# A change to a kernel

A Trainium2 kernel in Tile for eight cores. Each change is traced through the code before it is run; then its result is given, and at the end why.

## The reference

~~~python
import numpy as np
import jax
import jax.numpy as jnp
def _softmax(x, axis=-1):
    return jax.nn.softmax(x, axis=axis)
def _gelu(x):
    return jax.nn.gelu(x, approximate=True)
def _silu(x):
    return jax.nn.silu(x)
def _sigmoid(x):
    return jax.nn.sigmoid(x)
def _layernorm(x, axis=-1, eps=1e-05):
    m = jnp.mean(x, axis=axis, keepdims=True)
    v = jnp.var(x, axis=axis, keepdims=True)
    return (x - m) / jnp.sqrt(v + eps)
def _scatter_add(tgt, idx, src, axis=0):
    return tgt.at[idx].add(src)
def _segment_sum(src, seg, n):
    return jax.ops.segment_sum(src, seg, n)
kernel_name = 'mk_prb_d1_jaxref_r8_0222c1'
def setup_float32(seed: int=0):
    np.random.seed(seed)
    _w = jnp.asarray
    def _L0_attn_setup():
        import jax, jax.numpy as jnp
        import numpy as np
        D_MODEL = 256
        N_HEADS = 16
        HEAD_DIM = D_MODEL // N_HEADS
        NEG_BIG = -1e+30
        key = jax.random.key(0)
        ks = jax.random.split(key, 9)
        B, T = (2, 256)
        s_in = 1.0 / np.sqrt(D_MODEL)
        s_hd = 1.0 / np.sqrt(D_MODEL)
        return {'q_input': jax.random.normal(ks[0], (B, T, D_MODEL), dtype=jnp.float32), 'Wq': jax.random.normal(ks[1], (D_MODEL, D_MODEL), dtype=jnp.float32) * s_in, 'bq': jnp.zeros((D_MODEL,), dtype=jnp.float32), 'Wk': jax.random.normal(ks[2], (HEAD_DIM, D_MODEL), dtype=jnp.float32) * s_in, 'bk': jnp.zeros((HEAD_DIM,), dtype=jnp.float32), 'Wv': jax.random.normal(ks[3], (HEAD_DIM, D_MODEL), dtype=jnp.float32) * s_in, 'bv': jnp.zeros((HEAD_DIM,), dtype=jnp.float32), 'Wo': jax.random.normal(ks[4], (D_MODEL, D_MODEL), dtype=jnp.float32) * s_hd, 'bo': jnp.zeros((D_MODEL,), dtype=jnp.float32)}
    _L0_attn_in = _L0_attn_setup()
    def _L0_ffn_setup():
        import jax, jax.numpy as jnp
        import numpy as np
        H = 256
        M = 176
        E = 32
        TOPK = 6
        G = 8
        TOPK_G = 4
        SH = 2
        B, S = (1, 128)
        key = jax.random.key(0)
        ks = jax.random.split(key, 9)
        sc = 0.02
        return {'x': jax.random.normal(ks[0], (B, S, H), dtype=jnp.float32), 'w_router': jax.random.normal(ks[1], (H, E), dtype=jnp.float32) * sc, 'corr_bias': jax.random.normal(ks[2], (E,), dtype=jnp.float32) * 0.1, 'gate_w': jax.random.normal(ks[3], (E, H, M), dtype=jnp.float32) * sc, 'up_w': jax.random.normal(ks[4], (E, H, M), dtype=jnp.float32) * sc, 'down_w': jax.random.normal(ks[5], (E, M, H), dtype=jnp.float32) * sc, 'sh_gate_w': jax.random.normal(ks[6], (H, M * SH), dtype=jnp.float32) * sc, 'sh_up_w': jax.random.normal(ks[7], (H, M * SH), dtype=jnp.float32) * sc, 'sh_down_w': jax.random.normal(ks[8], (M * SH, H), dtype=jnp.float32) * sc}
    _L0_ffn_in = _L0_ffn_setup()
    _d = {'L0_attn_q_input': _L0_attn_in['q_input'], 'L0_attn_Wq': _L0_attn_in['Wq'], 'L0_attn_bq': _L0_attn_in['bq'], 'L0_attn_Wk': _L0_attn_in['Wk'], 'L0_attn_bk': _L0_attn_in['bk'], 'L0_attn_Wv': _L0_attn_in['Wv'], 'L0_attn_bv': _L0_attn_in['bv'], 'L0_attn_Wo': _L0_attn_in['Wo'], 'L0_attn_bo': _L0_attn_in['bo'], 'L0_ffn_w_router': _L0_ffn_in['w_router'], 'L0_ffn_corr_bias': _L0_ffn_in['corr_bias'], 'L0_ffn_gate_w': _L0_ffn_in['gate_w'], 'L0_ffn_up_w': _L0_ffn_in['up_w'], 'L0_ffn_down_w': _L0_ffn_in['down_w'], 'L0_ffn_sh_gate_w': _L0_ffn_in['sh_gate_w'], 'L0_ffn_sh_up_w': _L0_ffn_in['sh_up_w'], 'L0_ffn_sh_down_w': _L0_ffn_in['sh_down_w']}
    _x0 = _d['L0_attn_q_input']
    _d['L0_attn_q_input'] = jax.random.normal(jax.random.fold_in(jax.random.key(0), 1), (4, 512, 256), dtype=_x0.dtype)
    del _x0
    return _d
def reference_float32(L0_attn_q_input, L0_attn_Wq, L0_attn_bq, L0_attn_Wk, L0_attn_bk, L0_attn_Wv, L0_attn_bv, L0_attn_Wo, L0_attn_bo, L0_ffn_w_router, L0_ffn_corr_bias, L0_ffn_gate_w, L0_ffn_up_w, L0_ffn_down_w, L0_ffn_sh_gate_w, L0_ffn_sh_up_w, L0_ffn_sh_down_w):
    def _L0_attn_ref(q_input, Wq, bq, Wk, bk, Wv, bv, Wo, bo):
        import jax, jax.numpy as jnp
        import numpy as np
        D_MODEL = 256
        N_HEADS = 16
        HEAD_DIM = D_MODEL // N_HEADS
        NEG_BIG = -1e+30
        B, T, _ = q_input.shape
        scale = 1.0 / np.sqrt(HEAD_DIM)
        q = (q_input @ Wq.T + bq).reshape(B, T, N_HEADS, HEAD_DIM).transpose(0, 2, 1, 3)
        k = q_input @ Wk.T + bk
        v = q_input @ Wv.T + bv
        pos = jnp.arange(T)
        mask = pos[None, :] < pos[:, None]
        scores = jnp.einsum('bhtd,bsd->bhts', q, k) * scale
        scores = jnp.where(mask[None, None, :, :], scores, NEG_BIG)
        attn = jax.nn.softmax(scores, axis=-1)
        row_valid = jnp.any(mask, axis=-1)
        attn = attn * row_valid[None, None, :, None].astype(attn.dtype)
        out = jnp.einsum('bhts,bsd->bhtd', attn, v)
        out = out.transpose(0, 2, 1, 3).reshape(B, T, D_MODEL)
        out = out @ Wo.T + bo
        return out
    def _L0_ffn_ref(x, w_router, corr_bias, gate_w, up_w, down_w, sh_gate_w, sh_up_w, sh_down_w):
        import jax, jax.numpy as jnp
        import numpy as np
        H = 256
        M = 176
        E = 32
        TOPK = 6
        G = 8
        TOPK_G = 4
        SH = 2
        B, S = (1, 128)
        b, s, h = x.shape
        xf = x.reshape(-1, h)
        T = xf.shape[0]
        logits = xf @ w_router
        scores = jax.nn.sigmoid(logits)
        sfc = scores + corr_bias
        grp = sfc.reshape(T, G, E // G)
        top2, _ = jax.lax.top_k(grp, 2)
        group_scores = top2.sum(-1)
        _, gidx = jax.lax.top_k(group_scores, TOPK_G)
        group_mask = jax.nn.one_hot(gidx, G, dtype=jnp.float32).sum(axis=1) > 0
        score_mask = jnp.repeat(group_mask, E // G, axis=1)
        masked = jnp.where(score_mask, sfc, -jnp.inf)
        _, topk_idx = jax.lax.top_k(masked, TOPK)
        topk_w = jnp.take_along_axis(scores, topk_idx, axis=1)
        combine = jnp.zeros((T, E), dtype=x.dtype).at[jnp.arange(T)[:, None], topk_idx].add(topk_w)
        g = jnp.einsum('th,ehm->etm', xf, gate_w)
        u = jnp.einsum('th,ehm->etm', xf, up_w)
        eo = jnp.einsum('etm,emh->eth', jax.nn.silu(g) * u, down_w)
        routed = jnp.einsum('te,eth->th', combine, eo)
        shared = jax.nn.silu(xf @ sh_gate_w) * (xf @ sh_up_w) @ sh_down_w
        return (routed + shared).reshape(b, s, h)
    x = L0_attn_q_input
    xn = _layernorm(x, axis=-1)
    x = x + _L0_attn_ref(xn, L0_attn_Wq, L0_attn_bq, L0_attn_Wk, L0_attn_bk, L0_attn_Wv, L0_attn_bv, L0_attn_Wo, L0_attn_bo) + _L0_ffn_ref(xn, L0_ffn_w_router, L0_ffn_corr_bias, L0_ffn_gate_w, L0_ffn_up_w, L0_ffn_down_w, L0_ffn_sh_gate_w, L0_ffn_sh_up_w, L0_ffn_sh_down_w)
    return x
_drawn_inputs = setup_float32
def setup_float32(seed=0):
    import zlib
    import numpy as np
    out = dict(_drawn_inputs(seed))
    spreads = {'L0_attn_bq': (0.0, 0.594),
     'L0_attn_bk': (0.0, 0.8),
     'L0_attn_bv': (0.0, 0.1),
     'L0_attn_bo': (0.0, 0.1)}
    factors = {'L0_ffn_w_router': 4.273,
     'L0_ffn_corr_bias': 3.63,
     'L0_ffn_gate_w': 3.04,
     'L0_ffn_up_w': 3.011,
     'L0_ffn_down_w': 3.015,
     'L0_ffn_sh_gate_w': 2.975,
     'L0_ffn_sh_up_w': 2.924,
     'L0_ffn_sh_down_w': 2.929}
    for name, (base, spread) in spreads.items():
        noise = np.random.default_rng([zlib.crc32(name.encode()), seed]).standard_normal(out[name].shape)
        drawn = base * np.exp(spread * noise) if base else spread * noise
        out[name] = jnp.asarray(drawn.astype(out[name].dtype))
    for name, factor in factors.items():
        out[name] = (out[name] * factor).astype(out[name].dtype)
    return out
def setup_inputs():
    return {k: jnp.asarray(v).astype(jnp.bfloat16) for k, v in setup_float32(0).items()}
def reference(**inputs):
    out = reference_float32(**{k: v.astype(jnp.float32) for k, v in inputs.items()})
    return jax.tree.map(lambda v: v.astype(jnp.bfloat16), out)
~~~

## The kernel

This version passes the check below.

~~~python
import concourse.bass as bass
import concourse.tile as tile
from concourse import mybir
from concourse.masks import make_identity
BF = mybir.dt.bfloat16
F32 = mybir.dt.float32
ALU = mybir.AluOpType
ACT = mybir.ActivationFunctionType
AX = mybir.AxisListType
T = 512
NT = 4
D = 256
E = 32
EL = 16
M = 176
NH = 8
JG = 11
JR = 2 * JG
JT = JR + 2
SAFE2 = 4900.0
ALL8 = [list(range(8))]
PE, DVE, ACTE, POOL, SP = (mybir.EngineType.PE, mybir.EngineType.DVE, mybir.EngineType.Activation, mybir.EngineType.Pool, mybir.EngineType.SP)
def input_shard_spec():
    b = ("core_a", "core_b")
    return {
        "L0_attn_q_input": (b, None, None),
        "L0_attn_Wq": ("hbm", None),
        "L0_attn_bq": ("hbm",),
        "L0_attn_Wo": (None, "hbm"),
        "L0_ffn_gate_w": ("hbm", None, None),
        "L0_ffn_up_w": ("hbm", None, None),
        "L0_ffn_down_w": ("hbm", None, None),
        "L0_ffn_sh_gate_w": (None, "hbm"),
        "L0_ffn_sh_up_w": (None, "hbm"),
        "L0_ffn_sh_down_w": ("hbm", None),
    }
def kernel(tc, ins, outs):
    nc = tc.nc
    out = outs[0]
    x_d = ins["L0_attn_q_input"]
    with (
        tc.sbuf_pool(name="const", bufs=1) as cp,
        tc.sbuf_pool(name="wts", bufs=1) as wp,
        tc.sbuf_pool(name="act", bufs=1) as ap,
        tc.sbuf_pool(name="small", bufs=1) as sp,
        tc.sbuf_pool(name="work", bufs=4) as kp,
        tc.manual_schedule(),
    ):
        x_sb = ap.tile([128, NT, D], BF, name="x_sb")
        xr = x_d[0, :, :].rearrange("(n p) d -> p n d", p=128)
        wq_sb = wp.tile([128, D], BF, name="wq_sb")
        wkv_sb = wp.tile([32, D], BF, name="wkv_sb")
        wr = wp.tile([128, 2, E], BF, name="wr")
        gw = wp.tile([128, 2, EL + 1, M], BF, name="gw")
        uw = wp.tile([128, 2, EL + 1, M], BF, name="uw")
        dw = wp.tile([128, JT, D], BF, name="dw")
        cbias = wp.tile([128, E], BF, name="cbias")
        wo_sb = wp.tile([128, 2, 128], BF, name="wo_sb")
        bo_b = wp.tile([128, D], BF, name="bo_b")
        nc.sync.dma_start(out=x_sb[:, 0:2, :], in_=xr[:, 0:2, :])
        nc.scalar.dma_start(out=x_sb[:, 2:4, :], in_=xr[:, 2:4, :])
        nc.sync.dma_start(out=wq_sb[:], in_=ins["L0_attn_Wq"][:, :])
        nc.scalar.dma_start(out=wkv_sb[0:16, :], in_=ins["L0_attn_Wk"][:, :])
        nc.gpsimd.dma_start(out=wkv_sb[16:32, :], in_=ins["L0_attn_Wv"][:, :])
        nc.scalar.preload_act_table_set("natural_log_exp_and_others")
        nc.sync.dma_start(out=gw[:, :, EL, :], in_=ins["L0_ffn_sh_gate_w"][:, :].rearrange("(p k) m -> p k m", k=2))
        nc.sync.dma_start(out=uw[:, :, EL, :], in_=ins["L0_ffn_sh_up_w"][:, :].rearrange("(p k) m -> p k m", k=2))
        bv_b = wp.tile([128, 17], BF, name="bv_b")
        nc.vector.memset(bv_b[:], 1.0)
        nc.sync.dma_start(out=wr[:], in_=ins["L0_ffn_w_router"][:, :].rearrange("(p k) e -> p k e", k=2))
        nc.sync.dma_start(out=bv_b[:, 0:16], in_=ins["L0_attn_bv"][:].partition_broadcast(128))
        nc.sync.dma_start(out=cbias[:], in_=ins["L0_ffn_corr_bias"][:].partition_broadcast(128))
        for g in range(2):
            for w, nm in ((gw, "L0_ffn_gate_w"), (uw, "L0_ffn_up_w")):
                for k in range(2):
                    nc.sync.dma_start(out=w[:, k, g * 8 : (g + 1) * 8, :],
                                      in_=ins[nm][g * 8 : (g + 1) * 8, :, :].rearrange("e (p k) m -> k p e m", k=2)[k])
        for g in range(2):
            nc.sync.dma_start(out=dw[:, g * JG : (g + 1) * JG, :],
                              in_=ins["L0_ffn_down_w"][g * 8 : (g + 1) * 8, :, :].rearrange("e m h -> (e m) h").rearrange("(p j) h -> p j h", j=JG))
        nc.sync.dma_start(out=dw[:, JR, :], in_=ins["L0_ffn_sh_down_w"][0:128, :])
        nc.sync.dma_start(out=dw[0:48, JR + 1, :], in_=ins["L0_ffn_sh_down_w"][128:176, :])
        wqT = wp.tile([128, 2, 2, 4, 32], BF, name="wqT")
        wkT = wp.tile([128, 2, 4, 32], BF, name="wkT")
        wvT = wp.tile([128, 2, 17], BF, name="wvT")
        bq_r = wp.tile([1, 2, 4, 32], BF, name="bq_r")
        bk_r = wp.tile([1, 4, 32], BF, name="bk_r")
        ones = cp.tile([128, 128], BF, name="ones")
        eps = sp.tile([128, 1], F32, name="eps")
        nc.vector.memset(ones[:], 1.0)
        nc.vector.memset(wqT[:], 0.0)
        nc.vector.memset(bq_r[:], 0.0)
        nc.vector.memset(bk_r[:], 0.0)
        nc.vector.memset(bk_r[:, :, 16:17], 1.0)
        nc.vector.memset(eps[:], 1e-5)
        nc.vector.memset(wkT[:], 0.0)
        nc.vector.memset(wvT[:], 0.0)
        kz = ap.tile([128, 4, T], BF, name="kz")
        nc.vector.memset(kz[:], 0.0)
        ident = cp.tile([128, 128], BF, name="ident")
        make_identity(nc, ident[:])
        nc.gpsimd.dma_start(out=bq_r[:, :, :, 0:16], in_=ins["L0_attn_bq"][:].rearrange("(o s j d) -> o (s j) d", o=1, s=2, j=4))
        nc.gpsimd.dma_start(out=bk_r[:, :, 0:16], in_=ins["L0_attn_bk"][:].unsqueeze(0).unsqueeze(0).broadcast_to([1, 4, 16]))
        hsel = sp.tile([128, 4], BF, name="hsel")
        with nc.allow_low_precision("0 / 1 sums"):
            nc.vector.tensor_reduce(out=hsel[:], in_=ident[:].rearrange("p (j d) -> p j d", d=32), axis=AX.X, op=ALU.add)
        nmask = cp.tile([128, 128], F32, name="nmask")
        nc.gpsimd.memset(nmask[:], 0.0)
        nc.gpsimd.affine_select(out=nmask[:], in_=nmask[:], pattern=[[-1, 128]], base=0, channel_multiplier=1,
                                compare_op=ALU.is_gt, fill=-1e30)
        mpad = ap.tile([128, NT, 4, 32], BF, name="mpad")
        nc.gpsimd.memset(mpad[:], 0.0)
        nc.gpsimd.dma_start(out=wo_sb[:], in_=ins["L0_attn_Wo"][:, :].rearrange("(n p) h -> p n h", p=128))
        nc.gpsimd.dma_start(out=bo_b[:], in_=ins["L0_attn_bo"][:].partition_broadcast(128))
        shw = wp.tile([128, 2, 112], BF, name="shw")
        nc.gpsimd.memset(shw[:, :, 48:64], 0.0)
        nc.gpsimd.tensor_copy(out=shw[:, :, 0:48], in_=gw[:, :, EL, 128:176])
        nc.gpsimd.tensor_copy(out=shw[:, :, 64:112], in_=uw[:, :, EL, 128:176])
        pid = nc.gpsimd.partition_id()
        e_lo = (pid % 2) * EL
        stats = sp.tile([128, NT, 6], F32, name="stats")
        mv = sp.tile([128, NT, 2], F32, name="mv")
        rstd = sp.tile([128, NT], F32, name="rstd")
        xn = ap.tile([128, NT, D], BF, name="xn")
        xnT = ap.tile([128, 2, T], BF, name="xnT")
        xT = ap.tile([128, 2, T], BF, name="xT")
        qT = ap.tile([128, 2, T], BF, name="qT")
        sq = ap.tile([128, 3, T], BF, name="sq")
        v1 = ap.tile([128, NT, 17], BF, name="v1")
        woT = wp.tile([128, D], BF, name="woT")
        bcol = sp.tile([128, 3], F32, name="bcol")
        lgs = sp.tile([128, NT + 1, E], F32, name="lgs")
        flag = sp.tile([128, 1], mybir.dt.int32, name="flag")
        at = ap.tile([128, NT, 128], BF, name="at")
        hT = ap.tile([128, JT, T], BF, name="hT")
        cB = ap.tile([128, 2, T], BF, name="cB")
        mrow = sp.tile([128, NT, 4], F32, name="mrow")
        def square(eng, i, t):
            eng.tensor_tensor(out=sq[:, i, :], in0=t, in1=t, op=ALU.mult)
        with tc.psum_pool(name="ps_p", bufs=1) as pp:
            xn_ps = [pp.tile([128, 2, 2, 128], BF, name=f"xn_ps{m}", tag="ab"[m]) for m in range(2)]
            warm = pp.tile([128, T], F32, name="warm", tag="c")
            xt_ps = [pp.tile([128, 2, 2, 128], BF, name=f"xt_ps{m}", tag="de"[m]) for m in range(2)]
            b_ps = pp.tile([128, 3], F32, name="b_ps", tag="f")
            k_ps = pp.tile([128, T], F32, name="k_ps", tag="g")
            w_ps = pp.tile([128, 2, 256], BF, name="w_ps", tag="h")
            def warmup(n):
                for i in range(n):
                    nc.tensor.matmul(warm[:], lhsT=ones[:], rhs=ones[:].unsqueeze(1).broadcast_to([128, 4, 128]), start=True, stop=True)
            def xt(m):
                for n in (2 * m, 2 * m + 1):
                    for k in range(2):
                        nc.tensor.transpose(xt_ps[m][:, n % 2, k, :], x_sb[:, n, k::2], ident[:])
            def xtcopy(m):
                (nc.vector.tensor_copy if m else nc.scalar.copy)(
                    out=xT[:, :, m * 256 : (m + 1) * 256].rearrange("p k (n t) -> p n k t", n=2), in_=xt_ps[m][:])
            def rs(m):
                r2 = rstd[:, 2 * m : 2 * m + 2]
                nc.scalar.activation(out=r2, in_=mv[:, 2 * m : 2 * m + 2, 1], func=ACT.Ln, bias=eps[:])
                nc.scalar.activation(out=r2, in_=r2, func=ACT.Exp, scale=-0.5)
            def xnorm(m):
                for n in (2 * m, 2 * m + 1):
                    nc.vector.tensor_scalar(out=xn[:, n, :], in0=x_sb[:, n, :], scalar1=mv[:, n, 0:1], scalar2=rstd[:, n : n + 1],
                                            op0=ALU.subtract, op1=ALU.mult)
            def xnt(m):
                for n in (2 * m, 2 * m + 1):
                    for k in range(2):
                        nc.tensor.transpose(xn_ps[m][:, n % 2, k, :], xn[:, n, k::2], ident[:])
                (nc.vector.tensor_copy if m else nc.scalar.copy)(
                    out=xnT[:, :, m * 256 : (m + 1) * 256].rearrange("p k (n t) -> p n k t", n=2), in_=xn_ps[m][:])
            def kcopy(eng, j, lo, hi):
                p = slice(32 * j, 32 * j + 32)
                if eng is nc.scalar:
                    nc.scalar.activation(out=kz[p, j, lo:hi], in_=k_ps[p, lo:hi], func=ACT.Identity, bias=bcol[p, 2:3])
                else:
                    eng.tensor_scalar(out=kz[p, j, lo:hi], in0=k_ps[p, lo:hi], scalar1=bcol[p, 2:3], scalar2=None, op0=ALU.add)
            def qcopy(eng, s, lo, hi, t):
                if eng is nc.scalar:
                    nc.scalar.activation(out=qT[:, s, lo:hi], in_=t, func=ACT.Identity, scale=0.25, bias=bcol[:, s : s + 1])
                else:
                    eng.tensor_scalar(out=qT[:, s, lo:hi], in0=t, scalar1=0.25, scalar2=bcol[:, s : s + 1], op0=ALU.mult, op1=ALU.add)
            def proj(t, w, lo, hi):
                for k in range(2):
                    nc.tensor.matmul(t, lhsT=w[:, k].rearrange("p j d -> p (j d)"), rhs=xnT[:, k, lo:hi], start=(k == 0), stop=(k == 1))
            warmup(5)
            for m in range(2):
                for n in (2 * m, 2 * m + 1):
                    nc.vector.bn_stats(out=stats[:, n, :], in_=x_sb[:, n, :])
                for n in (2 * m, 2 * m + 1):
                    nc.vector.bn_aggr(out=mv[:, n, :], in_=stats[:, n, :])
            xt(0)
            rs(0)
            rs(1)
            xtcopy(0)
            warmup(1)
            for k in range(2):
                nc.tensor.transpose(w_ps[:, k, 0:128], wq_sb[:, k::2], ident[:])
                nc.tensor.transpose(w_ps[:, k, 128:160], wkv_sb[:, k::2], ident[0:32, 0:32])
            xt(1)
            xnorm(0)
            xnorm(1)
            nc.vector.tensor_copy(out=wkT[:, :, :, 0:16], in_=w_ps[:, :, 128:144].unsqueeze(2).broadcast_to([128, 2, 4, 16]))
            nc.vector.tensor_copy(out=wqT[:, :, :, :, 0:16].rearrange("p k s j d -> p k (s j) d"),
                                  in_=w_ps[:, :, 0:128].rearrange("p k (a d) -> p k a d", d=16))
            warmup(1)
            xnt(0)
            nc.scalar.preload_act_table_set("exp_and_others")
            for s in range(2):
                nc.tensor.matmul(b_ps[:, s : s + 1], lhsT=bq_r[:, s, :, :].rearrange("o j d -> o (j d)"), rhs=ones[0:1, 0:1], start=True, stop=True)
            nc.tensor.matmul(b_ps[:, 2:3], lhsT=bk_r[:].rearrange("o j d -> o (j d)"), rhs=ones[0:1, 0:1], start=True, stop=True)
            xnt(1)
            nc.vector.tensor_scalar(out=bcol[:, 0:2], in0=b_ps[:, 0:2], scalar1=0.25, scalar2=None, op0=ALU.mult)
            nc.vector.tensor_copy(out=bcol[:, 2:3], in_=b_ps[:, 2:3])
            q0 = [pp.tile([128, 256], F32, name=f"q0_ps{m}", tag="ca"[m]) for m in range(2)]
            q1 = pp.tile([128, T], F32, name="q1_ps", tag="f")
            proj(k_ps[:, 0:256], wkT, 0, 256)
            proj(q0[0][:], wqT[:, :, 0], 0, 256)
            proj(k_ps[:, 256:T], wkT, 256, T)
            proj(q0[1][:], wqT[:, :, 0], 256, T)
            proj(q1[:], wqT[:, :, 1], 0, T)
            qcopy(nc.vector, 0, 0, 256, q0[0][:])
            kcopy(nc.vector, 0, 0, 128)
            kcopy(nc.vector, 1, 0, 128)
            qcopy(nc.scalar, 0, 256, T, q0[1][:])
            kcopy(nc.scalar, 0, 128, T)
            kcopy(nc.scalar, 1, 128, T)
            qcopy(nc.vector, 1, 0, T, q1[:])
            nc.vector.tensor_copy(out=wvT[:, :, 0:16], in_=w_ps[:, :, 144:160])
            xtcopy(1)
            square(nc.gpsimd, 0, qT[:, 0, :])
            kcopy(nc.vector, 2, 0, T)
            kcopy(nc.vector, 3, 0, T)
        with (
            tc.psum_pool(name="ps_st", bufs=2, reuse_waits="tile") as pst,
            tc.psum_pool(name="ps_f", bufs=3, reuse_waits="tile") as pf,
            tc.psum_pool(name="ps_o", bufs=1, reuse_waits="tile") as po,
        ):
            KB = ((0,), (1, 3), (2,))
            UW = (512, 512, 256)
            qTf = qT[:].rearrange("p s t -> p (s t)")
            def logits():
                t = po.tile([128, T], F32, name="lg_ps", tag="o")
                lg = t[:, 0 : (NT + 1) * E].rearrange("p (n e) -> p n e", e=E)
                v_ps = t[:, 192 : 192 + NT * 17].rearrange("p (n d) -> p n d", d=17)
                for n in range(NT):
                    for k in range(2):
                        nc.tensor.matmul(v_ps[:, n, :], lhsT=xnT[:, k, n * 128 : (n + 1) * 128], rhs=wvT[:, k, :], start=(k == 0), stop=(k == 1))
                for k in range(2):
                    nc.tensor.matmul(lg[:, NT, :], lhsT=ones[:], rhs=wr[:, k, :], start=(k == 0), stop=(k == 1))
                for n in range(NT):
                    for k in range(2):
                        nc.tensor.matmul(lg[:, n, :], lhsT=xT[:, k, n * 128 : (n + 1) * 128], rhs=wr[:, k, :], start=(k == 0), stop=(k == 1))
                nc.vector.tensor_tensor(out=v1[:], in0=v_ps, in1=bv_b[:].unsqueeze(1).broadcast_to([128, NT, 17]), op=ALU.add)
                nc.vector.tensor_copy(out=lgs[:], in_=lg)
                square(nc.vector, 1, qT[:, 1, :])
                square(nc.vector, 2, kz[:, 0, :])
            def scores(u, s, redo):
                pair, i = divmod(u, 3)
                if redo:
                    st = [pf.tile([128, T], F32, name=f"s{hh}_ps", tag="f") for hh in range(2)]
                else:
                    st = [pst.tile([128, 2, T], F32, name="st", tag="st")]
                for hh in range(2):
                    t = st[hh] if redo else st[0][:, hh, :]
                    j = (2 * pair + hh) % 4
                    c = 0
                    for sb in KB[i]:
                        w = T - 128 * sb
                        nc.tensor.matmul(t[:, c : c + w], lhsT=kz[:, j, sb * 128 : (sb + 1) * 128], rhs=qTf[:, bass.ds(s * T + sb * 128, w)],
                                         start=True, stop=True, skip_group_check=True)
                        c += w
                return st
            pu = {}
            def newp(u):
                i = u % 3
                pu[u] = kp.tile([128, 2, UW[i]], BF, name=f"p{i}", tag=f"p{i}", bufs=3)
            def expo(u, st):
                w = UW[u % 3]
                if len(st) == 1:
                    nc.scalar.activation(out=pu[u][:], in_=st[0][:, :, 0:w], func=ACT.Exp)
                    return
                for hh in range(2):
                    nc.scalar.activation(out=pu[u][:, hh, :], in_=st[hh][:, 0:w], func=ACT.Exp)
            def mask(u):
                c = 0
                for sb in KB[u % 3]:
                    d = pu[u][:, :, c : c + 128]
                    nc.gpsimd.affine_select(out=d, in_=d, pattern=[[0, 2], [1, 128]], base=0, channel_multiplier=-1,
                                            compare_op=ALU.is_gt, fill=0.0)
                    c += T - 128 * sb
            def pv(h, o):
                pair, hh = divmod(h, 2)
                for n in range(NT):
                    for sb in range(n + 1):
                        p = pu[3 * pair + (0, 1, 2, 1)[sb]]
                        c = (384 if sb == 3 else 0) + (n - sb) * 128
                        nc.tensor.matmul(o[:, h % 4, n, :], lhsT=p[:, hh, c : c + 128], rhs=v1[:, sb, :], start=(sb == 0), stop=(sb == n))
            def norm(s, o):
                den = kp.tile([128, 4, NT, 1], F32, name="den")
                nc.vector.tensor_scalar(out=den[:], in0=o[:, :, :, 16:17], scalar1=1e-37, scalar2=None, op0=ALU.max)
                nc.vector.reciprocal(out=den[:], in_=den[:])
                nc.vector.tensor_tensor(out=at[:, :, bass.ds(s * 64, 64)].rearrange("p n (h d) -> p h n d", d=16), in0=o[:, :, :, 0:16],
                                        in1=den[:].broadcast_to([128, 4, NT, 16]), op=ALU.mult)
            def row_max(s):
                for n in range(NT):
                    w = (n + 1) * 128
                    nh = min(4, T // w)
                    for j in range(0, 4, nh):
                        t = po.tile([128, T], F32, name="s_ps", tag="o")
                        tv = t[:, 0 : nh * w].rearrange("p (j s) -> p j s", j=nh)
                        nc.tensor.matmul(tv, lhsT=qTf[:, bass.ds(s * T + n * 128, 128)], rhs=kz[:, j : j + nh, 0:w], start=True, stop=True)
                        nc.vector.tensor_tensor(out=tv[:, :, w - 128 : w], in0=tv[:, :, w - 128 : w],
                                                in1=nmask[:].unsqueeze(1).broadcast_to([128, nh, 128]), op=ALU.add)
                        nc.vector.tensor_reduce(out=mrow[:, n, j : j + nh], in_=tv, axis=AX.X, op=ALU.max, negate=True)
                    if n == 0:
                        nc.vector.memset(mrow[0:1, 0, :], 0.0)
                    nc.vector.tensor_copy(out=mpad[:, n, :, 16:17], in_=mrow[:, n, :].unsqueeze(2))
                t = po.tile([128, T], BF, name="mt_ps", tag="o")
                for n in range(NT):
                    nc.tensor.transpose(t[:, n * 128 : (n + 1) * 128], mpad[:, n, :, :].rearrange("p j d -> p (j d)"), ident[:])
                qs = qTf[:, bass.ds(s * T, T)]
                nc.vector.tensor_tensor(out=qs, in0=qs, in1=t[:], op=ALU.add)
            def bound():
                qn = po.tile([128, NT, 3, 4], F32, name="qn_ps", tag="o")
                for n in range(NT):
                    for s in (0, 1):
                        nc.tensor.matmul(qn[:, n, s, :], lhsT=sq[:, s, n * 128 : (n + 1) * 128], rhs=hsel[:], start=True, stop=True)
                    nc.tensor.matmul(qn[:, n, 2, 0:1], lhsT=sq[:, 2, n * 128 : (n + 1) * 128], rhs=ones[:, 0:1], start=True, stop=True)
                yield
                b2 = sp.tile([128, 2], BF, name="b2")
                nc.vector.tensor_reduce(out=b2[:, 0:1], in_=qn[:, :, 0:2, :], axis=AX.XYZ, op=ALU.max)
                nc.vector.tensor_reduce(out=b2[:, 1:2], in_=qn[:, :, 2, 0:1], axis=AX.XY, op=ALU.max)
                yield
                br = po.tile([128, 2, 128], F32, name="br_ps", tag="o")
                for a in range(2):
                    nc.tensor.matmul(br[0:1, a, :], lhsT=b2[:, a : a + 1], rhs=ident[:], start=True, stop=True)
                yield
                b1 = sp.tile([128, 3], F32, name="b1")
                nc.vector.tensor_reduce(out=b1[0:1, 0:2], in_=br[0:1, :, :], axis=AX.X, op=ALU.max)
                nc.vector.tensor_tensor(out=b1[0:1, 2:3], in0=b1[0:1, 0:1], in1=b1[0:1, 1:2], op=ALU.mult)
                nc.vector.tensor_scalar(out=flag[0:1, :], in0=b1[0:1, 2:3], scalar1=SAFE2, scalar2=None, op0=ALU.is_le)
                yield
            r1 = sp.tile([128, NT, E], F32, name="r1")
            msk = sp.tile([128, NT, E], F32, name="msk")
            sc = sp.tile([128, NT, E], F32, name="sc")
            sfc = sp.tile([128, NT, E], F32, name="sfc")
            cmb = sp.tile([128, NT, EL], BF, name="cmb")
            def router():
                nc.gpsimd.tensor_tensor(out=r1[:], in0=lgs[:, NT, :].unsqueeze(1).broadcast_to([128, NT, E]),
                                                in1=mv[:, :, 0:1].broadcast_to([128, NT, E]), op=ALU.mult)
                nc.gpsimd.tensor_tensor(out=r1[:], in0=lgs[:, 0:NT, :], in1=r1[:], op=ALU.subtract)
                nc.gpsimd.tensor_tensor(out=r1[:], in0=r1[:], in1=rstd[:].unsqueeze(2).broadcast_to([128, NT, E]), op=ALU.mult)
                yield
                nc.scalar.activation(out=sc[:], in_=r1[:], func=ACT.Tanh, scale=0.5)
                yield
                nc.gpsimd.tensor_scalar(out=sc[:], in0=sc[:], scalar1=0.5, scalar2=0.5, op0=ALU.mult, op1=ALU.add)
                nc.gpsimd.tensor_tensor(out=sfc[:], in0=sc[:], in1=cbias[:].unsqueeze(1).broadcast_to([128, NT, E]), op=ALU.add)
                yield
                v4 = sfc[:].rearrange("p n (g a b) -> p (n g) a b", a=2, b=2)
                mx = sp.tile([128, NT * 8, 2], F32, name="mx")
                mn = sp.tile([128, NT * 8, 2], F32, name="mn")
                gs = sp.tile([128, NT * 8], F32, name="gs")
                nc.vector.tensor_tensor(out=mx[:], in0=v4[:, :, :, 0], in1=v4[:, :, :, 1], op=ALU.max)
                nc.vector.tensor_tensor(out=mn[:], in0=v4[:, :, :, 0], in1=v4[:, :, :, 1], op=ALU.min)
                nc.vector.tensor_tensor(out=mn[:], in0=mx[:], in1=mn[:], op=ALU.add)
                nc.vector.tensor_tensor(out=gs[:], in0=mx[:, :, 0], in1=mx[:, :, 1], op=ALU.add)
                nc.vector.tensor_tensor(out=mn[:, :, 0], in0=mn[:, :, 0], in1=mn[:, :, 1], op=ALU.max)
                nc.vector.tensor_tensor(out=gs[:], in0=gs[:], in1=mn[:, :, 0], op=ALU.max)
                yield
                t8 = sp.tile([128, NT, 8], F32, name="t8")
                for n in range(NT):
                    nc.vector.max(out=t8[:, n, :], in_=gs[:, n * 8 : (n + 1) * 8])
                pen = sp.tile([128, NT, 8], F32, name="pen")
                gs3 = gs[:].rearrange("p (n g) -> p n g", g=8)
                nc.vector.tensor_tensor(out=pen[:], in0=gs3, in1=t8[:, :, 3:4].broadcast_to([128, NT, 8]), op=ALU.is_lt)
                yield
                nc.vector.scalar_tensor_tensor(
                    out=msk[:].rearrange("p n (g a) -> p (n g) a", a=4),
                    in0=pen[:].rearrange("p n g -> p (n g)").unsqueeze(2).broadcast_to([128, NT * 8, 4]), scalar=-1e30,
                    in1=sfc[:].rearrange("p n (g a) -> p (n g) a", a=4), op0=ALU.mult, op1=ALU.add)
                t8b = sp.tile([128, NT, 8], F32, name="t8b")
                for n in range(NT):
                    nc.vector.max(out=t8b[:, n, :], in_=msk[:, n, :])
                nc.vector.tensor_tensor(out=msk[:], in0=msk[:], in1=t8b[:, :, 5:6].broadcast_to([128, NT, E]), op=ALU.is_ge)
                yield
            def cols(w, jt, k):
                if jt < JR:
                    g, j = divmod(jt, JG)
                    return w[:, k, g * 8 : (g + 1) * 8, :].rearrange("p e m -> p (e m)")[:, j::JG]
                return w[:, k, EL, 0:128]
            def gate_up(jt, wide=False):
                if wide:
                    st = pst.tile([128, 2, T], F32, name="st", tag="st")
                g = st[:, 0, :] if wide else pf.tile([128, T], F32, name="g_ps", tag="f")[:]
                if jt == JT - 1:
                    for k in range(2):
                        nc.tensor.matmul(g[0:112, :], lhsT=shw[:, k, :], rhs=xnT[:, k, :], start=(k == 0), stop=(k == 1))
                    yield
                    yield g[0:48, :], g[64:112, :]
                    return
                for k in range(2):
                    nc.tensor.matmul(g, lhsT=cols(gw, jt, k), rhs=xnT[:, k, :], start=(k == 0), stop=(k == 1))
                yield
                u = st[:, 1, :] if wide else pf.tile([128, T], F32, name="u_ps", tag="f")[:]
                for k in range(2):
                    nc.tensor.matmul(u, lhsT=cols(uw, jt, k), rhs=xnT[:, k, :], start=(k == 0), stop=(k == 1))
                yield g, u
            def early_tanh(jt, g):
                r = 128 if jt < JT - 1 else 48
                e = kp.tile([128, T], F32, name="eg", tag="eg", bufs=2)
                nc.scalar.activation(out=e[0:r, :], in_=g, func=ACT.Tanh, scale=0.5)
                return e[0:r, :]
            def early_mul(jt, e, g, u):
                r = 128 if jt < JT - 1 else 48
                nc.vector.scalar_tensor_tensor(out=e, in0=e, scalar=1.0, in1=g, op0=ALU.add, op1=ALU.mult)
                nc.vector.scalar_tensor_tensor(out=hT[0:r, jt, :], in0=e, scalar=0.5, in1=u, op0=ALU.mult, op1=ALU.mult)
            def attend(units, set_of, fill=None, redo=False):
                o = None
                for u in range(units + 2):
                    if u < units:
                        st = scores(u, set_of(u), redo)
                        newp(u)
                        expo(u, st)
                        mask(u)
                    if fill:
                        fill(u)
                    if u >= 4 and u % 3 == 1:
                        pair = (u - 4) // 3
                        if pair % 2 == 0:
                            o = po.tile([128, 4, NT, 17], F32, name="o_ps", tag="o")
                        for h in (2 * pair, 2 * pair + 1):
                            pv(h, o)
                        if pair % 2:
                            norm(set_of(3 * pair), o)
            gens, rt, bd = {}, router(), bound()
            def gate(jt):
                gens[jt] = gate_up(jt)
                next(gens[jt])
            def up_pe(jt):
                gens[jt] = next(gens[jt])
            def up_post(jt):
                g, u = gens[jt]
                early_mul(jt, early_tanh(jt, g), g, u)
            def up(jt):
                up_pe(jt)
                up_post(jt)
            ahead = {}
            def rows_pe(jt):
                gen = gate_up(jt, wide=jt % 3 != 2)
                next(gen)
                ahead[jt] = next(gen)
            def rows_post(jt):
                g, u = ahead.pop(jt)
                sg = kp.tile([128, T], BF, name="sg")
                nc.scalar.activation(out=sg[:], in_=g, func=ACT.Silu)
                nc.vector.tensor_tensor(out=hT[:, jt, :], in0=u, in1=sg[:], op=ALU.mult)
            STEPS = {
                0: (logits, lambda: next(rt),),
                1: (lambda: gate(JR),),
                2: (lambda: up_pe(JR), lambda: next(bd), lambda: next(bd), lambda: next(rt)),
                3: (lambda: next(bd), lambda: next(bd), lambda: up_post(JR), lambda: gate(JR + 1), lambda: up(JR + 1), lambda: next(rt)),
                5: (lambda: gate(0), lambda: next(rt), lambda: next(rt)),
                6: (lambda: up(0),),
                8: (lambda: gate(1), lambda: next(rt)),
                9: (lambda: up(1),),
                11: (lambda: nc.scalar.preload_act_table_set("silu_and_others"),),
                12: (lambda: rows_pe(2), lambda: rows_pe(3)),
                13: (lambda: rows_post(2),),
            }
            def fill(u):
                for step in STEPS.get(u, ()):
                    step()
            attend(12, lambda u: u // 6, fill)
            rows_pe(4)
            safe = nc.values_load(flag[0:1, 0:1], engines=(PE, DVE, ACTE, POOL, SP), min_val=0, max_val=1)
            with tc.If(safe < 1, preferred_fallthrough_block=False):
                with tc.For_i(0, 2) as s:
                    row_max(s)
                    attend(6, lambda u: s, redo=True)
                nc.scalar.preload_act_table_set("silu_and_others")
            xb = ap.tile([128, NT, D], F32, name="xb")
            cx = sp.tile([128, NT, EL, 16], BF, name="cx")
            nc.gpsimd.tensor_tensor(out=cmb[:], in0=msk[:, :, bass.ds(e_lo, EL)], in1=sc[:, :, bass.ds(e_lo, EL)], op=ALU.mult)
            nc.gpsimd.tensor_copy(out=cx[:], in_=cmb[:].unsqueeze(3).broadcast_to([128, NT, EL, 16]))
            for n in range(NT):
                nc.gpsimd.tensor_tensor(out=xb[:, n, :], in0=x_sb[:, n, :], in1=bo_b[:], op=ALU.add)
            atT = ap.tile([128, NT, 128], BF, name="atT")
            fin = ap.tile([128, NT, 4, D], BF, name="fin")
            out_r = out[:, :, :].rearrange("b (n p) d -> n p b d", p=128)
            def weigh(j0, j1, n):
                ts = slice(n * 128, (n + 1) * 128)
                nc.vector.tensor_tensor(out=hT[:, j0:j1, ts], in0=hT[:, j0:j1, ts],
                                        in1=cB[:, j0 // JG, ts].unsqueeze(1).broadcast_to([128, j1 - j0, 128]), op=ALU.mult)
            WEIGH = {15: (0, 6), 16: (6, JG), 18: (JG, 17), 20: (17, 19), 21: (19, 22)}
            for jt in range(3, JR):
                if jt not in ahead:
                    rows_pe(jt)
                rows_post(jt)
                if jt == 5:
                    t = po.tile([128, D], BF, name="tpo", tag="o")
                    for k in range(2):
                        nc.tensor.transpose(t[:, k * 128 : (k + 1) * 128], wo_sb[:, k, :], ident[:])
                    nc.scalar.copy(out=woT[:], in_=t[:])
                if jt in (9, 10):
                    t = po.tile([128, T], BF, name="cb_ps", tag="o")
                    for n in range(NT):
                        nc.tensor.transpose(t[:, n * 128 : (n + 1) * 128],
                                            cx[:, n, (jt - 9) * 8 : (jt - 8) * 8, :].rearrange("p e r -> p (e r)"), ident[:])
                    nc.scalar.copy(out=cB[:, jt - 9, :], in_=t[:])
                if jt == 6:
                    t = po.tile([128, T], BF, name="at_ps", tag="o")
                    for n in range(NT):
                        nc.tensor.transpose(t[:, n * 128 : (n + 1) * 128], at[:, n, :], ident[:])
                    nc.scalar.copy(out=atT[:].rearrange("p n t -> p (n t)"), in_=t[:])
                if jt in WEIGH:
                    weigh(*WEIGH[jt], 0)
            CH = ((0, 0, D), (1, 0, D), (2, 0, D), (3, 0, 128), (3, 128, 128))
            every = [ap.tile([128, 8, w], BF, name=f"every{i}") for i, (_, _, w) in enumerate(CH)]
            with tc.collective(replica_groups=ALL8, shared_outs=[e[:] for e in every], sems=len(CH)) as cc:
                def finish(i):
                    n, c, w = CH[i]
                    cc.wait_inc(cc.sems[i], 16, acquire=[every[i][:]])
                    ev = every[i][:].rearrange("p (b two) d -> p b two d", two=2)
                    for h, q in enumerate((nc.sync, nc.scalar)):
                        b = slice(2 * h, 2 * h + 2)
                        nc.vector.tensor_tensor(out=fin[:, n, b, c : c + w], in0=ev[:, b, 0, :], in1=ev[:, b, 1, :], op=ALU.add)
                        q.dma_start(out=out_r[n][:, b, c : c + w], in_=fin[:, n, b, c : c + w])
                for i, (n, c, w) in enumerate(CH):
                    ts = slice(n * 128, (n + 1) * 128)
                    cs = slice(c, c + w)
                    y = pf.tile([128, w], F32, name="y_ps", tag="f")
                    nc.tensor.matmul(y[:], lhsT=atT[:, n, :], rhs=woT[:, cs], start=True, stop=False)
                    for m, jt in enumerate((JR, JR + 1, *range(JR))):
                        r = 128 if jt < JT - 1 else 48
                        nc.tensor.matmul(y[:], lhsT=hT[0:r, jt, ts], rhs=dw[0:r, jt, cs], start=False, stop=(m == JT - 1))
                    if i < 2:
                        for m in ((1,), (2, 3))[i]:
                            weigh(0, JG, m)
                            weigh(JG, JR, m)
                    po_sb = ap.tile([128, w], BF, name=f"po_sb{i}")
                    nc.vector.scalar_tensor_tensor(out=po_sb[:], in0=xb[:, n, cs], scalar=0.5, in1=y[:], op0=ALU.mult, op1=ALU.add)
                    cc.remote_dma_broadcast_einops(every[i][:], po_sb[:], remote_sem=cc.sems[i], repeat="R p f -> S p R f")
                    if i:
                        finish(i - 1)
                finish(len(CH) - 1)
~~~

## The check

Each version is built for the chip and then run in the instruction-level simulator with its race detector on. The run must end, and the outputs must be finite and agree with the reference within bounds. A version can fail by a data race, a semaphore race, a deadlock, NaN or inf, wrong values, a read of memory that it has not written, or a refusal by the build. The simulator fills memory that was never written with NaN and refuses most reads of bytes that still belong to an earlier tile. Tile gives a tile its slot at its first write; tiles of one tag take their slots in the order in which the code first writes them, while other ready work may be reordered; a deadlock over slots is found when the kernel is built.

## Change 1, to the kernel above

~~~diff
--- before.py
+++ after.py
@@ -66,7 +66,6 @@
         nc.sync.dma_start(out=gw[:, :, EL, :], in_=ins["L0_ffn_sh_gate_w"][:, :].rearrange("(p k) m -> p k m", k=2))
         nc.sync.dma_start(out=uw[:, :, EL, :], in_=ins["L0_ffn_sh_up_w"][:, :].rearrange("(p k) m -> p k m", k=2))
         bv_b = wp.tile([128, 17], BF, name="bv_b")
-        nc.vector.memset(bv_b[:], 1.0)
         nc.sync.dma_start(out=wr[:], in_=ins["L0_ffn_w_router"][:, :].rearrange("(p k) e -> p k e", k=2))
         nc.sync.dma_start(out=bv_b[:, 0:16], in_=ins["L0_attn_bv"][:].partition_broadcast(128))
         nc.sync.dma_start(out=cbias[:], in_=ins["L0_ffn_corr_bias"][:].partition_broadcast(128))
@@ -92,6 +91,7 @@
         nc.vector.memset(bq_r[:], 0.0)
         nc.vector.memset(bk_r[:], 0.0)
         nc.vector.memset(bk_r[:, :, 16:17], 1.0)
+        nc.vector.memset(bv_b[:], 1.0)
         nc.vector.memset(eps[:], 1e-5)
         nc.vector.memset(wkT[:], 0.0)
         nc.vector.memset(wvT[:], 0.0)
@@ -202,6 +202,7 @@
             nc.vector.tensor_copy(out=wkT[:, :, :, 0:16], in_=w_ps[:, :, 128:144].unsqueeze(2).broadcast_to([128, 2, 4, 16]))
             nc.vector.tensor_copy(out=wqT[:, :, :, :, 0:16].rearrange("p k s j d -> p k (s j) d"),
                                   in_=w_ps[:, :, 0:128].rearrange("p k (a d) -> p k a d", d=16))
+            nc.vector.tensor_copy(out=wvT[:, :, 0:16], in_=w_ps[:, :, 144:160])
             warmup(1)
             xnt(0)
             nc.scalar.preload_act_table_set("exp_and_others")
@@ -212,21 +213,17 @@
             nc.vector.tensor_scalar(out=bcol[:, 0:2], in0=b_ps[:, 0:2], scalar1=0.25, scalar2=None, op0=ALU.mult)
             nc.vector.tensor_copy(out=bcol[:, 2:3], in_=b_ps[:, 2:3])
             q0 = [pp.tile([128, 256], F32, name=f"q0_ps{m}", tag="ca"[m]) for m in range(2)]
-            q1 = pp.tile([128, T], F32, name="q1_ps", tag="f")
             proj(k_ps[:, 0:256], wkT, 0, 256)
             proj(q0[0][:], wqT[:, :, 0], 0, 256)
             proj(k_ps[:, 256:T], wkT, 256, T)
             proj(q0[1][:], wqT[:, :, 0], 256, T)
-            proj(q1[:], wqT[:, :, 1], 0, T)
+            xtcopy(1)
             qcopy(nc.vector, 0, 0, 256, q0[0][:])
             kcopy(nc.vector, 0, 0, 128)
             kcopy(nc.vector, 1, 0, 128)
+            kcopy(nc.vector, 1, 128, T)
             qcopy(nc.scalar, 0, 256, T, q0[1][:])
             kcopy(nc.scalar, 0, 128, T)
-            kcopy(nc.scalar, 1, 128, T)
-            qcopy(nc.vector, 1, 0, T, q1[:])
-            nc.vector.tensor_copy(out=wvT[:, :, 0:16], in_=w_ps[:, :, 144:160])
-            xtcopy(1)
             square(nc.gpsimd, 0, qT[:, 0, :])
             kcopy(nc.vector, 2, 0, T)
             kcopy(nc.vector, 3, 0, T)
@@ -238,6 +235,8 @@
             KB = ((0,), (1, 3), (2,))
             UW = (512, 512, 256)
             qTf = qT[:].rearrange("p s t -> p (s t)")
+            q1 = pf.tile([128, T], F32, name="q1_ps", tag="f")
+            proj(q1[:], wqT[:, :, 1], 0, T)
             def logits():
                 t = po.tile([128, T], F32, name="lg_ps", tag="o")
                 lg = t[:, 0 : (NT + 1) * E].rearrange("p (n e) -> p n e", e=E)
@@ -252,6 +251,7 @@
                         nc.tensor.matmul(lg[:, n, :], lhsT=xT[:, k, n * 128 : (n + 1) * 128], rhs=wr[:, k, :], start=(k == 0), stop=(k == 1))
                 nc.vector.tensor_tensor(out=v1[:], in0=v_ps, in1=bv_b[:].unsqueeze(1).broadcast_to([128, NT, 17]), op=ALU.add)
                 nc.vector.tensor_copy(out=lgs[:], in_=lg)
+                qcopy(nc.vector, 1, 0, T, q1[:])
                 square(nc.vector, 1, qT[:, 1, :])
                 square(nc.vector, 2, kz[:, 0, :])
             def scores(u, s, redo):
@@ -321,7 +321,7 @@
                 qs = qTf[:, bass.ds(s * T, T)]
                 nc.vector.tensor_tensor(out=qs, in0=qs, in1=t[:], op=ALU.add)
             def bound():
-                qn = po.tile([128, NT, 3, 4], F32, name="qn_ps", tag="o")
+                qn = pf.tile([128, NT, 3, 4], F32, name="qn_ps", tag="f")
                 for n in range(NT):
                     for s in (0, 1):
                         nc.tensor.matmul(qn[:, n, s, :], lhsT=sq[:, s, n * 128 : (n + 1) * 128], rhs=hsel[:], start=True, stop=True)
@@ -331,7 +331,7 @@
                 nc.vector.tensor_reduce(out=b2[:, 0:1], in_=qn[:, :, 0:2, :], axis=AX.XYZ, op=ALU.max)
                 nc.vector.tensor_reduce(out=b2[:, 1:2], in_=qn[:, :, 2, 0:1], axis=AX.XY, op=ALU.max)
                 yield
-                br = po.tile([128, 2, 128], F32, name="br_ps", tag="o")
+                br = pf.tile([128, 2, 128], F32, name="br_ps", tag="f")
                 for a in range(2):
                     nc.tensor.matmul(br[0:1, a, :], lhsT=b2[:, a : a + 1], rhs=ident[:], start=True, stop=True)
                 yield
@@ -457,9 +457,10 @@
             STEPS = {
                 0: (logits, lambda: next(rt),),
                 1: (lambda: gate(JR),),
-                2: (lambda: up_pe(JR), lambda: next(bd), lambda: next(bd), lambda: next(rt)),
-                3: (lambda: next(bd), lambda: next(bd), lambda: up_post(JR), lambda: gate(JR + 1), lambda: up(JR + 1), lambda: next(rt)),
-                5: (lambda: gate(0), lambda: next(rt), lambda: next(rt)),
+                2: (lambda: up(JR), lambda: next(rt)),
+                3: (lambda: gate(JR + 1), lambda: up(JR + 1), lambda: next(rt)),
+                4: (lambda: next(bd), lambda: next(bd)),
+                5: (lambda: next(bd), lambda: gate(0), lambda: next(bd), lambda: next(rt), lambda: next(rt)),
                 6: (lambda: up(0),),
                 8: (lambda: gate(1), lambda: next(rt)),
                 9: (lambda: up(1),),
~~~

### Trace

1. The hunks, in order.
   - H1 removes `nc.vector.memset(bv_b[:], 1.0)` from between the `bv_b` tile and the sync DMAs.
   - H2 adds the same memset after the `bk_r` memsets, touching bv_b [128, 17].
   - H3 moves the copy into `wvT[:, :, 0:16]` up, next to the `wkT` and `wqT` copies. It reads w_ps (tag "h").
   - H4 drops `q1` from pool `pp` (tag "f") together with its projection, moves `xtcopy(1)` earlier, and puts `kcopy(1, 128, T)` on the Vector engine.
   - H5 creates `q1` in pool `pf` (tag "f", 3 slots) and projects it before `logits` is defined.
   - H6 puts the `q1` evacuation inside `logits()`, before the two squares.
   - H7 and H8 move `qn` and `br` from `po` tag "o" to `pf` tag "f".
   - H9 reschedules STEPS 2, 3, 4 and 5.

2. H1 and H2: which write of bv_b comes last? In the earlier code the order was memset of all 17 columns, then `nc.sync.dma_start(out=bv_b[:, 0:16], in_=ins["L0_attn_bv"]...)`. That left columns 0 to 15 holding bv and column 16 holding 1.0. After the change the DMA line still stands in the first block, just after the load of `wr`. The memset now stands below the loops over `gw`, `uw` and `dw`, after `nc.vector.memset(bk_r[:, :, 16:17], 1.0)`. In program order the DMA is therefore the first writer and the memset the second.

3. Could these two writes race instead? Both are plain accesses to one tile, and Tile records write-after-write dependences from the order of the code. The memset on the Vector queue thus gets a wait on the DMA's completion, so the order is fixed: bv lands, then all 17 columns become 1.0. No later line writes bv_b, and its only reader is `nc.vector.tensor_tensor(out=v1[:], in0=v_ps, in1=bv_b[:]...)` in `logits`. The bias is lost on every schedule, with no race and no unwritten byte.

4. Could the wait deadlock? The Vector queue now holds the memset until the bv DMA finishes. That DMA sits on the sync queue behind loads from DRAM into fresh tiles, none of which waits for the Vector engine; the DMA's former wait on the memset is gone. There is no cycle, only a stall.

5. How large is the error? The check's inputs draw bv as 0.1 times normal noise, so the values lie near 0, while the kernel adds 1.0. The v columns are shifted by 1 - bv, about 1. For row t of at least 1 the attention weights sum to 1: the denominator is column 16, where wvT is zero and the bias 1.0 gives 1. Each of the 256 attention outputs is therefore off by about 1. Multiplying by Wo, whose entries have spread 1/16, gives an error of spread about sqrt(256)/16 = 1 in every output column. The result x is itself of order 1 to a few. Row 0 has zero probabilities and escapes; the other 511 rows of each batch do not. This is finite and far from the reference.

6. H3: the full-tile `nc.vector.memset(wvT[:], 0.0)` comes earlier, and the transposes into `w_ps[:, k, 128:160]` precede the copy. Columns 144 to 159 are those of Wv, since the Wv rows are 16 to 31 of wkv_sb. The read is of written bytes.

7. H4: `xtcopy(1)` reads xt_ps[1], written by `xt(1)` above, and fills the second half of xT, which `logits` reads later. `kcopy(nc.vector, 1, 128, T)` reads k_ps[32:64, 128:512]; both projections into k_ps precede it, and bcol[:, 2:3] is written. It takes one PSUM input and writes bf16 to SBUF, which is legal. All of kz is still covered: head rows 0 and 1 in two pieces each, 2 and 3 whole.

8. H5: do the banks fit? pst takes 2 slots of 2 banks (4), pf takes 3 and po takes 1, a total of 8. q1 is [128, 512] fp32, exactly one 2 KiB bank. The first write of q1 waits for the old `pp` tile in its bank; the readers of those tiles are all issued earlier and none needs q1.

9. H6: is qT[:, 1, :] ready where it is read? `attend` uses `set_of(u) = u // 6`, so units 0 to 5 read set 0 only and unit 6 is the first reader of set 1. `logits` runs in fill(0). The square of qT[:, 1] follows the evacuation, and `square(nc.gpsimd, 0, ...)` uses set 0.

10. H7 to H9: run the three slots of "f" in code order.
    - q1 takes slot A and is released after step 0.
    - g of JR takes B at step 1, and u of JR takes C at step 2; `up(JR)` consumes both at once.
    - Step 3: the single tile of JR + 1 takes A after q1's reader, and `up(JR + 1)` consumes it.
    - Step 4: qn takes B, and its two maxima follow in the second `next(bd)`.
    - Step 5: br takes C, g of 0 takes A, and then the last `next(bd)` reads br.
    - Step 6: u of 0 takes B after qn's readers.

    Every wait points to an earlier instruction, so no cycle forms.

11. Is `flag` still computed? bound() yields four times; steps 4 and 5 make 2 + 2 calls, so the fourth reaches the `flag` write before `nc.values_load`. The generator `rt` receives 1 (step 0), 1 (2), 1 (3), 2 (5) and 1 (8), which is 6 calls in both versions, although it has a seventh stage: the yields are after r1, Tanh, sfc, the maxima, pen and msk, which is 6. The count agrees. po tag "o" now holds lg, then o_ps from u = 4, also in code order.

12. Weighing. The moves of q1, qn, br and the copies close. The fault is the memset placed below the DMA into the same tile: certain on every schedule, ordered, finite, and about one unit in size on nearly all rows. The forecast is that the run ends cleanly and the outputs miss the reference, as wrong values.

Verdict before the run: it gives wrong values (chance of passing: 3 in 100).

### Result

The version gave wrong values.

~~~text
AssertionError: relative error 7.953416e-01 > 2e-2
assert 0.7953415870833898 < 0.02
~~~

## Trying a fix

Steps 2, 3 and 5 of the trace found this fault: the memset of all 17 columns of `bv_b` follows the bias DMA into columns 0 to 15, so `v1` gets 1.0 for bv. The relative error 0.795 against the bound 0.02 is that shift. Filling only column 16, which the DMA never writes, keeps the memset late.

~~~diff
--- before.py
+++ after.py
@@ -92,5 +92,5 @@
         nc.vector.memset(bk_r[:], 0.0)
         nc.vector.memset(bk_r[:, :, 16:17], 1.0)
-        nc.vector.memset(bv_b[:], 1.0)
+        nc.vector.memset(bv_b[:, 16:17], 1.0)
         nc.vector.memset(eps[:], 1e-5)
         nc.vector.memset(wkT[:], 0.0)
~~~

The DMA fills columns 0 to 15 and the memset column 16, so all 17 columns are written once and neither write can overwrite the other. The denominator column stays 1.0. The remaining risk is a second fault among the moved tiles `q1`, `qn` and `br`, whose three slots of tag "f" the trace counted without a cycle, with every reader ahead of the reuse. Chance of passing: 90 in 100.

The patched version passed the check.

The run confirms that the narrowed memset cures the fault in the simulator; the patched version was not run on a chip. The memset stays at its late place, so the patch gives up no part of the change and adds no order: it removes the overlap between the two writers. The moves of `q1`, `qn` and `br` passed together with it, and no run tested one of them alone. Moving the full memset back above the DMA would also keep the bias, but it would take back that part of the change.

## Why change 1 failed

Of two overlapping writes to one tile, the later in code order decides the bytes they share. The rule comes from the write order in the code together with Tile's tracking of write-after-write dependences. Before the change the memset stood above the DMA, so the partial load overwrote the fill. A chip would be harmed as well: the ordered program itself computes with the wrong bias. Not run on a chip.

The trace in hindsight. The forecast was right, and by the real cause. Step 2 decided it, and step 3 rightly excluded a race.

Step 11 is false in "although it has a seventh stage": `router()` has 6 yields, after r1, Tanh, sfc, the maxima, pen and msk, and the 6 calls reach all of them; the step's own ending says so.

The patched version keeps the moves of `q1`, `qn` and `br` and passes, which settles those doubts for the simulator, for the moves taken together.

To carry over. When a memset moves past a DMA into the same tile, list the writers of each column in the new code order, and check that the full-tile fill does not come after the partial load.
